# A change to a kernel

A Trainium2 kernel in Tile for eight cores. Each change is traced through the code before it is run; then its result is given, and at the end why.

## The inputs

From the reference program:

~~~python
kernel_name = 'mk_hybrid_d1_jaxref_r8_5ee010'
~~~

The reference program's inputs, by name, type and shape, before any split over the cores:

~~~text
L0_attn_a_tokens: bfloat16 [8, 256, 128]
L0_attn_a_Wq: bfloat16 [128, 256]
L0_attn_a_Wkv: bfloat16 [128, 1280]
L0_attn_a_Wout: bfloat16 [1024, 128]
L0_attn_b_W: bfloat16 [32, 128]
L0_attn_b_b: bfloat16 [32]
L0_ffn_gate_w: bfloat16 [32, 128]
L0_ffn_expert_gate: bfloat16 [32, 64, 128]
L0_ffn_expert_up: bfloat16 [32, 64, 128]
L0_ffn_expert_down: bfloat16 [32, 128, 64]
L0_ffn_shared_gate_w: bfloat16 [64, 128]
L0_ffn_shared_up_w: bfloat16 [64, 128]
L0_ffn_shared_down_w: bfloat16 [128, 64]
~~~

## The kernel

This version passes the check below.

~~~python
import numpy as np
import concourse.bass as bass
import concourse.tile as tile
from concourse import mybir
A = mybir.AluOpType
F = mybir.ActivationFunctionType
X = mybir.AxisListType.X
bf = mybir.dt.bfloat16
h16 = mybir.dt.float16
f32 = mybir.dt.float32
def input_shard_spec():
    return {"L0_attn_a_tokens": (("core_a", "core_b", "hbm"), None, None)}
C_ID, C_NAT, C_64, C_Z, C_ONE, C_END = 32, 192, 200, 202, 362, 490
def _consts():
    p = np.arange(128)
    c = np.zeros((128, C_END))
    c[:, C_ID:C_ID + 128] = np.eye(128)
    c[:, C_NAT:C_NAT + 8] = p[:, None] // 16 == np.arange(8)[None, :]
    c[:, C_64:C_64 + 2] = p[:, None] // 64 == np.arange(2)[None, :]
    for d in range(32):
        c[d, C_Z + d + 31] = 1.0
    c[:, C_ONE:C_ONE + 128] = 1.0
    return c.astype(np.float16)
class Plan:
    def __init__(self, nbanks):
        self.ops, self.wr, self.nb = [], {}, nbanks
        self.phys = {}
    def op(self, eng, dur, fn, r=(), w=(), banks=(), keep=0, bias=0.0):
        deps = set()
        for t in r:
            assert t in self.wr, t
            deps |= set(self.wr[t])
        i = len(self.ops)
        for t in w:
            self.wr.setdefault(t, []).append(i)
        self.ops.append(dict(i=i, eng=eng, dur=dur, fn=fn, deps=deps, banks=tuple(banks), keep=keep, bias=bias))
        return i
    def avail(self, tok, t):
        i = self.op("EXT", 0.0, None, w=[tok])
        self.ops[i]["at"] = t
    def lat(self, a, b):
        if a == "EXT":
            return 0.0
        v = {"PE": 0.20, "DVE": 0.127, "ACT": 0.15, "POOL": 0.09}[a]
        if a == b == "PE":
            return 0.0
        if a == b == "ACT":
            return 0.2
        return v + (0.07 if b == "PE" else 0.0)
    def run(self):
        ops, n = self.ops, len(self.ops)
        succ = [[] for _ in range(n)]
        for o in ops:
            for d in o["deps"]:
                succ[d].append(o["i"])
        tail = [0.0] * n
        for o in reversed(ops):
            i = o["i"]
            tail[i] = o["dur"] + max([tail[j] + self.lat(o["eng"], ops[j]["eng"]) for j in succ[i]], default=0.0)
        users = {}
        for o in ops:
            for b in o["banks"]:
                users.setdefault(b, []).append(o["i"])
        fin = {o["i"]: o["at"] for o in ops if o["eng"] == "EXT"}
        engf = {}
        pend = [o for o in ops if o["eng"] != "EXT"]
        slot = {}
        free = [0.0] * self.nb
        left = {b: len(u) for b, u in users.items()}
        bend = {b: 0.0 for b in users}
        order = []
        while pend:
            cand = {}
            for o in pend:
                if any(d not in fin for d in o["deps"]):
                    continue
                s = engf.get(o["eng"], 0.0)
                for d in o["deps"]:
                    s = max(s, fin[d] + self.lat(ops[d]["eng"], o["eng"]))
                new = [b for b in o["banks"] if b not in slot]
                if new:
                    fs = sorted(f for f in free if f is not None)
                    if len(fs) < len(new) + o["keep"]:
                        continue
                    s = max(s, fs[len(new) - 1])
                    if o["keep"] and fs[len(new) + o["keep"] - 1] > s + 0.5:
                        s = fs[len(new) + o["keep"] - 1] - 0.5
                cand.setdefault(o["eng"], []).append((s, tail[o["i"]] + o["bias"], o))
            assert cand, ("stuck", [k for k in slot if left[k]])
            best = None
            for e, l in cand.items():
                m = min(c[0] for c in l)
                c = max((c for c in l if c[0] <= m + (0.12 if e != "PE" else 0.06)), key=lambda c: c[1])
                if best is None or c[0] < best[0]:
                    best = c
            s, _, o = best
            pend.remove(o)
            for b in o["banks"]:
                if b not in slot:
                    k = min((f, j) for j, f in enumerate(free) if f is not None)[1]
                    slot[b], free[k] = k, None
                    self.phys[b] = k
            f = s + o["dur"]
            fin[o["i"]] = f
            engf[o["eng"]] = f
            for b in o["banks"]:
                left[b] -= 1
                bend[b] = max(bend[b], f + 0.2)
                if left[b] == 0:
                    free[slot[b]] = bend[b]
            order.append((s, o))
        self.order = order
        return max(fin.values())
def kernel(tc, ins, outs):
    nc = tc.nc
    V, S, P, T = nc.vector, nc.scalar, nc.gpsimd, nc.tensor
    out = outs[0]
    I = {k.replace("L0_", ""): v for k, v in ins.items()}
    ctab = nc.inline_tensor(_consts(), name="ctab")
    with tc.sbuf_pool(name="cst", bufs=1) as cp, tc.psum_pool(name="ps", bufs=1) as pp:
        nm_ = [0]
        def sb(shape, dt, name="t"):
            nm_[0] += 1
            return cp.tile(shape, dt, name="%s_%d" % (name, nm_[0]))
        bk = [pp.tile([128, 512], f32, name="bank%d" % i) for i in range(8)]
        pl = Plan(8)
        def B(b, dt=f32):
            a = bk[pl.phys[b]][:]
            return a if dt == f32 else a.bitcast(dt)
        epst = sb([128, 1], f32, "eps")
        V.memset(epst[:], 1e-5)
        dum = sb([128, 1], f32, "dum")
        S.activation(out=dum[:], in_=epst[:], func=F.Sqrt)
        xb = sb([128, 2, 128], bf, "xb")
        nc.sync.dma_start(out=xb[:], in_=I["attn_a_tokens"][0, :, :].rearrange("(t p) d -> p t d", p=128))
        wkvd = I["attn_a_Wkv"][:, :].rearrange("d (h c) -> d h c", c=80)
        wk = sb([128, 16, 16], bf, "wk")
        nc.scalar.dma_start(out=wk[:], in_=wkvd[:, :, 0:16])
        cst = sb([128, C_END], h16, "cst")
        nc.sync.dma_start(out=cst[:], in_=ctab[:, :])
        wv = sb([128, 1024], bf, "wv")
        nc.scalar.dma_start(out=wv[:].rearrange("d (h c) -> d h c", c=64), in_=wkvd[:, :, 16:80])
        wq = sb([128, 256], bf, "wq")
        nc.sync.dma_start(out=wq[:], in_=I["attn_a_Wq"][:, :])
        gT = sb([128, 32], bf, "gT")
        nc.sync.dma_start_transpose(out=gT[:], in_=I["ffn_gate_w"][:, :])
        egT = sb([128, 17, 128], bf, "egT")
        euT = sb([128, 17, 128], bf, "euT")
        edT = sb([128, 17, 128], bf, "edT")
        V.memset(egT[:, 16, 64:128], 0.0)
        V.memset(euT[:, 16, 64:128], 0.0)
        eg = I["ffn_expert_gate"][:, :, :].rearrange("e i d -> (e i) d")
        eu = I["ffn_expert_up"][:, :, :].rearrange("e i d -> (e i) d")
        edd = I["ffn_expert_down"]
        nc.sync.dma_start_transpose(out=egT[:, 0:16, :], in_=eg)
        nc.sync.dma_start_transpose(out=euT[:, 0:16, :], in_=eu)
        wo = sb([128, 8, 128], bf, "wo")
        nc.scalar.dma_start(out=wo[:], in_=I["attn_a_Wout"][:, :].rearrange("(a p) d -> p a d", p=128))
        nc.sync.dma_start_transpose(out=egT[:, 16, 0:64], in_=I["ffn_shared_gate_w"][:, :])
        nc.sync.dma_start_transpose(out=euT[:, 16, 0:64], in_=I["ffn_shared_up_w"][:, :])
        ed = sb([128, 34, 64], bf, "ed")
        V.memset(ed[:, 33, :], 0.0)
        nc.scalar.dma_start(out=ed[:, 0:32, :], in_=edd[:, :, :].rearrange("e d i -> d e i"))
        nc.sync.dma_start(out=ed[:, 32, :], in_=I["ffn_shared_down_w"][:, :])
        nc.sync.dma_start_transpose(out=edT[:], in_=ed[:].rearrange("p e i -> p (e i)"))
        wbT = sb([128, 32], bf, "wbT")
        nc.sync.dma_start_transpose(out=wbT[:], in_=I["attn_b_W"][:, :])
        bb = sb([1, 32], bf, "bb")
        nc.sync.dma_start(out=bb[:], in_=I["attn_b_b"][:].unsqueeze(0))
        ident = cst[:, C_ID:C_ID + 128]
        sel_nat = cst[:, C_NAT:C_NAT + 8]
        sel64 = cst[:, C_64:C_64 + 2]
        zsh = cst[0:32, C_Z:C_Z + 160]
        ones1 = cst[0:1, C_ONE:C_ONE + 128]
        ones = cst[:, C_ONE:C_ONE + 128]
        mh = sb([128, 16], f32, "mh")
        V.memset(mh[:], -0.5)
        wk2 = sb([128, 2, 2, 8, 16], bf, "wk2")
        V.memset(wk2[:], 0.0)
        wn0 = {}
        for key in [(tt, ph) for ph in "fg" for tt in (1, 0)]:
            wn0[key] = sb([128, 128], h16, "wnp")
            V.memset(wn0[key][:], 0.0)
        ysel = sb([128, 32, 64], h16, "ysel")
        id32 = sb([128, 128], f32, "id32")
        gc = sb([128, 32], f32, "gc")
        for tok, t in (("xb", 2.4), ("wk", 3.6), ("cst", 3.3), ("wq", 4.2), ("wv", 5.5), ("gT", 7.0), ("wo", 11.0),
                       ("egT", 9.0), ("euT", 11.0), ("sgu", 12.0), ("edT", 16.0), ("wbT", 17.0), ("bb", 17.0)):
            pl.avail(tok, t)
        def ps(n):
            return 0.066 + n * 0.00105
        def s16(n):
            return 0.068 + n * 0.00052
        def ac(n):
            return 0.052 + n * 0.000832
        def po(n):
            return 0.14 + n * 0.0019
        op = pl.op
        def dve(dur, fn, r=(), w=(), banks=(), **k):
            return op("DVE", dur, fn, r, w, banks, **k)
        def act(dur, fn, r=(), w=(), banks=(), **k):
            return op("ACT", dur, fn, r, w, banks, **k)
        def pool(dur, fn, r=(), w=(), banks=(), **k):
            return op("POOL", dur, fn, r, w, banks, **k)
        def pe(dur, fn, r=(), w=(), banks=(), **k):
            return op("PE", dur, fn, r, w, banks, **k)
        wkvv = wk[:].rearrange("p (t l) c -> p t l c", t=2)
        for t in range(2):
            def f(t=t):
                for par in range(2):
                    P.tensor_copy(out=wk2[:, t, par, par::2, :], in_=wkvv[:, t, par::2, :])
            pool(0.36, f, ["wk"], [("wk2", t)])
        pool(4.1, lambda: P.tensor_copy(out=ysel[:], in_=cst[:, C_ID:C_ID + 32].unsqueeze(2).to_broadcast([128, 32, 64])),
             ["cst"], ["ysel"], bias=-5)
        pool(0.4, lambda: P.tensor_copy(out=id32[:], in_=ident), ["cst"], ["id32"], bias=-5)
        pe(0.1, lambda: T.matmul(B("gm")[:, 0:32], lhsT=ones, rhs=gT[:], start=True, stop=True), ["cst", "gT"], ["gm"], ["gm"])
        dve(0.1, lambda: V.scalar_tensor_tensor(out=gc[:], in0=B("gm")[:, 0:32], scalar=-1.0 / 128, in1=gT[:],
                                                op0=A.mult, op1=A.add), ["gm"], ["gc"], ["gm"])
        pool(0.25, lambda: P.tensor_scalar(out=wbT[:], in0=wbT[:], scalar1=0.5, scalar2=None, op0=A.mult), ["wbT"], ["wbT2"])
        pool(0.25, lambda: P.tensor_scalar(out=bb[:], in0=bb[:], scalar1=0.5, scalar2=None, op0=A.mult), ["bb"], ["bb2"])
        st0, mv0 = sb([128, 2, 6], f32), sb([128, 2, 2], f32)
        sd0, rs0 = sb([128, 2], f32), sb([128, 2], f32)
        xna = [sb([128, 128], h16, "xna") for _ in range(2)]
        xnT = sb([128, 256], h16, "xnT")
        for tt in range(2):
            dve(0.202, lambda tt=tt: V.bn_stats(out=st0[:, tt, :], in_=xb[:, tt, :]), ["xb"], [("st0", tt)])
            dve(0.075, lambda tt=tt: V.bn_aggr(out=mv0[:, tt, :], in_=st0[:, tt, :].unsqueeze(1)), [("st0", tt)], ["mv0"])
        act(0.19, lambda: S.activation(out=sd0[:], in_=mv0[:, :, 1], func=F.Sqrt, bias=epst[:]), ["mv0"], ["sd0"])
        dve(0.08, lambda: V.reciprocal(out=rs0[:], in_=sd0[:]), ["sd0"], ["rs0"])
        for tt in range(2):
            dve(0.223, lambda tt=tt: V.tensor_scalar(out=xna[tt][:], in0=xb[:, tt, :], scalar1=mv0[:, tt, 0:1],
                                                     scalar2=rs0[:, tt:tt + 1], op0=A.subtract, op1=A.mult),
                ["rs0"], [("xna", tt)])
            pe(0.11, lambda tt=tt: T.transpose(B("xnT", h16)[:, tt * 128:(tt + 1) * 128], xna[tt][:], ident),
               [("xna", tt), "cst"], ["xnTp"], ["xnT"])
        dve(0.2, lambda: V.tensor_copy(out=xnT[:], in_=B("xnT", h16)[:, 0:256]), ["xnTp"], ["xnT"], ["xnT"])
        qsb, ksb = sb([128, 2, 256], h16, "qsb"), sb([128, 2, 2, 256], h16, "ksb")
        sqk, sqq, vsq = sb([128, 2, 2, 256], bf, "sqk"), sb([128, 2, 256], bf, "sqq"), sb([128, 8, 256], bf, "vsq")
        def f():
            for t in range(2):
                T.matmul(B("q")[:, t * 256:(t + 1) * 256], lhsT=wq[:, t * 128:(t + 1) * 128], rhs=xnT[:], start=True, stop=True)
        pe(0.43, f, ["xnT", "wq"], ["qp"], ["q"])
        act(ac(512), lambda: S.copy(out=qsb[:].rearrange("p t n -> p (t n)"), in_=B("q")), ["qp"], ["q"], ["q"])
        pool(po(512), lambda: P.tensor_tensor(out=sqq[:], in0=qsb[:], in1=qsb[:], op=A.mult), ["q"], ["sqq"])
        for t in range(2):
            def f(t=t):
                for par in range(2):
                    T.matmul(B(("k", t))[:, par * 256:(par + 1) * 256], lhsT=wk2[:, t, par, :, :].rearrange("p l c -> p (l c)"),
                             rhs=xnT[:], start=True, stop=True)
            pe(0.43, f, ["xnT", ("wk2", t)], [("kp", t)], [("k", t)])
            dve(ps(512), lambda t=t: V.tensor_copy(out=ksb[:, t, :, :].rearrange("p a n -> p (a n)"), in_=B(("k", t))),
                [("kp", t)], [("k", t)], [("k", t)])
            dve(s16(512), lambda t=t: V.tensor_tensor(out=sqk[:, t, :, :], in0=ksb[:, t, :, :], in1=ksb[:, t, :, :], op=A.mult),
                [("k", t)], [("sqk", t)])
        for m in range(4):
            def f(m=m):
                for j in range(2):
                    mm = m * 2 + j
                    T.matmul(B(("vT", m))[:, j * 256:(j + 1) * 256], lhsT=wv[:, mm * 128:(mm + 1) * 128], rhs=xnT[:],
                             start=True, stop=True)
            pe(0.3, f, ["xnT", "wv"], [("vTp", m)], [("vT", m)])
            act(ac(512), lambda m=m: S.activation(out=vsq[:, 2 * m:2 * m + 2, :].rearrange("p m n -> p (m n)"),
                                                  in_=B(("vT", m)), func=F.Square), [("vTp", m)], [("vsq", m)], [("vT", m)])
        def f():
            for tt in range(2):
                for t in range(2):
                    o = tt * 16 + t * 8
                    for par in range(2):
                        T.matmul(B("kst")[:, o:o + 8], lhsT=sqk[:, t, par, tt * 128:(tt + 1) * 128], rhs=sel_nat,
                                 start=par == 0, stop=par == 1)
        pe(0.3, f, [("sqk", 0), ("sqk", 1)], ["kst"], ["kst"])
        for m in range(4):
            def f(m=m):
                for tt in range(2):
                    for j in range(2):
                        o = tt * 16 + (2 * m + j) * 2
                        T.matmul(B("vst")[:, o:o + 2], lhsT=vsq[:, 2 * m + j, tt * 128:(tt + 1) * 128], rhs=sel64,
                                 start=True, stop=True)
            pe(0.15, f, [("vsq", m)], ["vst"], ["vst"])
        ck, cv, cc = (sb([128, 32], f32) for _ in range(3))
        dve(0.1, lambda: V.tensor_scalar(out=ck[:], in0=B("kst")[:, 0:32], scalar1=1e-24, scalar2=None, op0=A.max),
            ["kst"], ["ck"], ["kst"])
        act(0.08, lambda: S.activation(out=cv[:], in_=B("vst")[:, 0:32], func=F.Sqrt), ["vst"], ["cv"], ["vst"])
        act(1.4, lambda: S.activation(out=dum[:], in_=cv[:, 0:1], func=F.Silu), ["cv"], ["silu"])
        dve(0.1, lambda: V.scalar_tensor_tensor(out=cc[:], in0=cv[:], scalar=1e-12, in1=ck[:], op0=A.max, op1=A.mult),
            ["cv", "ck"], ["cc0"])
        dve(0.27, lambda: V.reciprocal(out=cc[:], in_=cc[:]), ["cc0"], ["cc"])
        vh = sb([128, 2, 16, 64], bf, "vh")
        for hf in range(2):
            for jt in range(2):
                pe(0.43, lambda jt=jt, hf=hf: T.matmul(B(("vp", jt, hf)), lhsT=xnT[:, jt * 128:(jt + 1) * 128],
                                                       rhs=wv[:, hf * 512:(hf + 1) * 512], start=True, stop=True),
                   ["xnT", "wv", "cv"], [("vpp", jt, hf)], [("vp", jt, hf)])
                dve(ps(512), lambda jt=jt, hf=hf: V.tensor_tensor(
                    out=vh[:, jt, hf * 8:hf * 8 + 8, :], in0=B(("vp", jt, hf)).rearrange("p (h v) -> p h v", v=64),
                    in1=cc[:, jt * 16 + hf * 8:jt * 16 + hf * 8 + 8].unsqueeze(2).to_broadcast([128, 8, 64]), op=A.mult),
                    [("vpp", jt, hf), "cc"], [("vh", hf)], [("vp", jt, hf)])
        qn2, qn4 = sb([128, 32], f32), sb([128, 32], f32)
        def f():
            for tt in range(2):
                for t in range(2):
                    o = tt * 16 + t * 8
                    T.matmul(B("qst")[:, o:o + 8], lhsT=sqq[:, t, tt * 128:(tt + 1) * 128], rhs=sel_nat, start=True, stop=True)
        pe(0.15, f, ["sqq"], ["qst"], ["qst"])
        dve(0.1, lambda: V.tensor_scalar(out=qn2[:], in0=B("qst")[:, 0:32], scalar1=1e-24, scalar2=None, op0=A.max),
            ["qst"], ["qn20"], ["qst"])
        dve(0.27, lambda: V.reciprocal(out=qn2[:], in_=qn2[:]), ["qn20"], ["qn2"])
        dve(0.1, lambda: V.tensor_tensor(out=qn4[:], in0=qn2[:], in1=qn2[:], op=A.mult), ["qn2"], ["qn4"])
        def attn(tt, ci):
            ts_ = slice(tt * 128, (tt + 1) * 128)
            on = []
            for t in range(2):
                for gp in range(2):
                    K = ("sim", tt, t, gp)
                    def f(t=t, gp=gp, K=K):
                        for par in range(2):
                            for jt in range(2):
                                for s in range(2):
                                    g = gp * 2 + s
                                    o = (par * 2 + jt) * 128
                                    T.matmul(B(K + (s,))[:, o:o + 128],
                                             lhsT=ksb[32 * g:32 * g + 32, t, par, jt * 128:(jt + 1) * 128],
                                             rhs=qsb[32 * g:32 * g + 32, t, ts_], start=True, stop=True,
                                             tile_position=(32 * g, 0))
                    pe(0.5, f, ["q", ("k", t)], [K], [K + (0,), K + (1,)], keep=1)
                    for s in range(2):
                        at, a2 = sb([128, 512], h16, "at"), sb([128, 512], bf, "a2")
                        act(ac(512), lambda at=at, K=K, s=s: S.activation(out=at[:], in_=B(K + (s,)), func=F.Relu),
                            [K], [("at",) + K + (s,)], [K + (s,)])
                        def f(eng, at=at, a2=a2):
                            eng.tensor_tensor(out=a2[:], in0=at[:], in1=at[:], op=A.mult)
                        ci[0] += 1
                        if ci[0] % 4 == 2:
                            pool(po(512), lambda f=f: f(P), [("at",) + K + (s,)], [("a2",) + K + (s,)])
                        else:
                            dve(s16(512), lambda f=f: f(V), [("at",) + K + (s,)], [("a2",) + K + (s,)])
                        g = gp * 2 + s
                        ob = ("ops", tt, t)
                        def f(g=g, t=t, a2=a2, ob=ob):
                            a2v = a2[:].rearrange("p (a j i) -> p a j i", a=2, j=2)
                            for jt in range(2):
                                for par in range(2):
                                    T.matmul(B(ob)[par * 64:(par + 1) * 64, g * 128:(g + 1) * 128],
                                             lhsT=vh[:, jt, t * 8 + 2 * g + par, :], rhs=a2v[:, par, jt, :],
                                             start=jt == 0, stop=jt == 1, tile_position=(0, 64 * par))
                        pe(0.25, f, [("a2",) + K + (s,), ("vh", t)], [ob], [ob])
                ob = ("ops", tt, t)
                N = ("nrm", tt, t)
                osb, osq, onn = sb([128, 512], bf, "osb"), sb([128, 512], bf, "osq"), sb([128, 512], h16, "on")
                z, rn, n, u, th = (sb([128, 8], f32) for _ in range(5))
                rr = sb([128, 8], bf)
                o = tt * 16 + t * 8
                act(ac(512), lambda osb=osb, ob=ob: S.copy(out=osb[:], in_=B(ob)), [ob], [N + ("osb",)], [ob])
                dve(s16(512), lambda osb=osb, osq=osq: V.tensor_tensor(out=osq[:], in0=osb[:], in1=osb[:], op=A.mult),
                    [N + ("osb",)], [N + ("osq",)])
                def f(N=N, osq=osq):
                    for g in range(4):
                        T.matmul(B(N)[:, g * 2:g * 2 + 2], lhsT=osq[:, g * 128:(g + 1) * 128], rhs=sel64, start=True, stop=True)
                pe(0.15, f, [N + ("osq",)], [N + ("st",)], [N])
                dve(0.08, lambda N=N, z=z, o=o: V.tensor_tensor(out=z[:], in0=B(N)[:, 0:8], in1=qn4[:, o:o + 8], op=A.mult),
                    [N + ("st",), "qn4"], [N + ("z0",)], [N])
                dve(0.08, lambda z=z: V.tensor_scalar(out=z[:], in0=z[:], scalar1=1e-24, scalar2=None, op0=A.max),
                    [N + ("z0",)], [N + ("z",)])
                pool(1.62, lambda z=z, rn=rn: P.tensor_tensor(out=rn[:], in0=z[:], in1=mh[:, 0:8], op=A.pow),
                     [N + ("z",)], [N + ("rn",)])
                dve(0.08, lambda z=z, rn=rn, n=n: V.tensor_tensor(out=n[:], in0=z[:], in1=rn[:], op=A.mult),
                    [N + ("rn",)], [N + ("n",)])
                pool(0.16, lambda u=u, rn=rn, o=o: P.tensor_tensor(out=u[:], in0=rn[:], in1=qn2[:, o:o + 8], op=A.mult),
                     [N + ("rn",)], [N + ("u",)])
                act(0.1, lambda th=th, n=n: S.activation(out=th[:], in_=n[:], func=F.Tanh), [N + ("n",), "silu"], [N + ("th",)])
                dve(0.08, lambda rr=rr, th=th, u=u: V.tensor_tensor(out=rr[:], in0=th[:], in1=u[:], op=A.mult),
                    [N + ("th",), N + ("u",)], [N + ("r",)])
                E = ("ex", tt, t)
                def f(E=E, rr=rr):
                    for g in range(4):
                        for s in range(2):
                            T.matmul(B(E)[s * 64:(s + 1) * 64, g * 128:(g + 1) * 128],
                                     lhsT=rr[:, g * 2 + s:g * 2 + s + 1].to_broadcast([128, 64]),
                                     rhs=ident, start=True, stop=True, tile_position=(0, 64 * s))
                pe(0.3, f, [N + ("r",)], [E], [E])
                dve(ps(512), lambda E=E, onn=onn, osb=osb: V.tensor_tensor(out=onn[:], in0=osb[:], in1=B(E), op=A.mult),
                    [E], [("on", tt, t)], [E])
                on.append(onn)
            W = ("wo", tt)
            for t in range(2):
                def f(t=t, W=W):
                    for p in range(4):
                        T.matmul(B(W)[:, 0:128], lhsT=on[t][:, p * 128:p * 128 + 128], rhs=wo[:, t * 4 + p, :],
                                 start=t == 0 and p == 0, stop=t == 1 and p == 3)
                pe(0.3, f, [("on", tt, t), "wo"] + ([W + (0,)] if t else []), [W + (t,)], [W])
            x1 = sb([128, 128], f32, "x1")
            dve(0.2, lambda: V.tensor_tensor(out=x1[:], in0=B(W)[:, 0:128], in1=xb[:, tt, :], op=A.add),
                [W + (1,)], [("x1", tt)], [W])
            return x1
        def ln(x, xt, key):
            st, mv, ve, rs = sb([128, 6], f32), sb([128, 2], f32), sb([128, 1], f32), sb([128, 1], f32)
            xn, xT = sb([128, 128], h16, "xn"), sb([128, 128], h16, "xT")
            k = lambda s: (s,) + key
            dve(0.2, lambda: V.bn_stats(out=st[:], in_=x[:]), [xt], [k("lst")])
            dve(0.075, lambda: V.bn_aggr(out=mv[:], in_=st[:].unsqueeze(1)), [k("lst")], [k("mv")])
            dve(0.07, lambda: V.tensor_scalar(out=ve[:], in0=mv[:, 1:2], scalar1=1e-5, scalar2=None, op0=A.add), [k("mv")], [k("ve")])
            pool(0.505, lambda: P.tensor_tensor(out=rs[:], in0=ve[:], in1=mh[:, 0:1], op=A.pow), [k("ve")], [k("rs")])
            dve(0.256, lambda: V.tensor_scalar(out=xn[:], in0=x[:], scalar1=mv[:, 0:1], scalar2=rs[:], op0=A.subtract, op1=A.mult),
                [k("rs")], [k("xn")])
            pe(0.11, lambda: T.transpose(B(k("xnp"), h16)[:, 0:128], xn[:], ident), [k("xn")], [k("xnp")], [k("xnp")])
            dve(0.13, lambda: V.tensor_copy(out=xT[:], in_=B(k("xnp"), h16)[:, 0:128]), [k("xnp")], [k("xT")], [k("xnp")])
            return rs, xn, xT
        def ffn(tt, ph, x, xt, dst, dt_):
            key = (tt, ph)
            k = lambda s: (s,) + key
            rs, xn, xT = ln(x, xt, key)
            xT32 = sb([128, 128], f32, "xT32")
            pe(0.25, lambda: T.transpose(B(k("tx"))[:, 0:128], x[:], id32[:]), [xt, "id32"], [k("tx")], [k("tx")])
            act(ac(128), lambda: S.copy(out=xT32[:], in_=B(k("tx"))[:, 0:128]), [k("tx")], [k("xT32")], [k("tx")])
            pe(0.3, lambda: T.matmul(B(k("lg"))[:, 0:32], lhsT=xT32[:], rhs=gc[:], start=True, stop=True),
               [k("xT32"), "gc"], [k("lg")], [k("lg")])
            rh, th, th1, gs, gtop, t8 = sb([128, 1], f32), sb([128, 32], f32), sb([128, 32], f32), sb([128, 8], f32), sb([128, 8], f32), sb([128, 8], f32)
            mk, ws = sb([128, 8, 4], f32), sb([128, 1], f32)
            wn, wnT = wn0[key], sb([128, 128], h16, "wnT")
            mkf = mk[:].rearrange("p g k -> p (g k)")
            pool(0.175, lambda: P.tensor_scalar(out=rh[:], in0=rs[:], scalar1=0.5, scalar2=None, op0=A.mult), [k("rs")], [k("rh")])
            act(0.17, lambda: S.activation(out=th[:], in_=B(k("lg"))[:, 0:32], func=F.Tanh, scale=rh[:]),
                [k("lg"), k("rh")], [k("th")], [k("lg")])
            pool(0.25, lambda: P.tensor_scalar(out=th1[:], in0=th[:], scalar1=1.0, scalar2=None, op0=A.add), [k("th")], [k("th1")])
            dve(0.1, lambda: V.tensor_reduce(out=gs[:], in_=th[:].rearrange("p (g k) -> p g k", k=4), axis=X, op=A.add),
                [k("th")], [k("gs")])
            dve(0.08, lambda: V.max(out=gtop[:], in_=gs[:]), [k("gs")], [k("gtop")])
            dve(0.163, lambda: V.scalar_tensor_tensor(
                out=mk[:], in0=gs[:].unsqueeze(2).to_broadcast([128, 8, 4]), scalar=gtop[:, 3:4],
                in1=th1[:].rearrange("p (g k) -> p g k", k=4), op0=A.is_ge, op1=A.mult), [k("gtop"), k("th1")], [k("mk")])
            dve(0.1, lambda: V.max(out=t8[:], in_=mkf), [k("mk")], [k("t8")])
            dve(0.163, lambda: V.scalar_tensor_tensor(out=wn[:, 0:32], in0=mkf, scalar=t8[:, 7:8], in1=mkf, op0=A.is_ge,
                                                      op1=A.mult, accum_out=ws[:]), [k("t8")], [k("wn")])
            pe(0.11, lambda: T.transpose(B(k("wnp"), h16)[:, 0:128], wn[:], ident), [k("wn")], [k("wnp")], [k("wnp")])
            act(ac(128), lambda: S.copy(out=wnT[:], in_=B(k("wnp"), h16)[:, 0:128]), [k("wnp")], [k("wnT")], [k("wnp")])
            dve(0.07, lambda: V.tensor_scalar(out=ws[:], in0=ws[:], scalar1=2e-12, scalar2=None, op0=A.max), [k("wn")], [k("ws0")])
            dve(0.075, lambda: V.reciprocal(out=ws[:], in_=ws[:]), [k("ws0")], [k("ws")])
            ssg, hsh, xs = sb([128, 128], h16), sb([128, 128], h16), sb([128, 128], f32)
            def f():
                T.matmul(B(k("sh"))[:, 0:128], lhsT=egT[:, 16, :], rhs=xT[:], start=True, stop=True)
                T.matmul(B(k("sh"))[:, 128:256], lhsT=euT[:, 16, :], rhs=xT[:], start=True, stop=True)
            pe(0.2, f, [k("xT"), "sgu"], [k("sh")], [k("sh")])
            act(ac(128), lambda: S.activation(out=ssg[:], in_=B(k("sh"))[:, 0:128], func=F.Silu), [k("sh")], [k("ssg")], [k("sh")])
            dve(ps(128), lambda: V.tensor_tensor(out=hsh[:], in0=ssg[:], in1=B(k("sh"))[:, 128:256], op=A.mult),
                [k("ssg")], [k("hsh")], [k("sh")])
            pe(0.1, lambda: T.matmul(B(k("sh"))[:, 256:384], lhsT=hsh[:], rhs=edT[:, 16, :], start=True, stop=True),
               [k("hsh"), "edT"], [k("sho")], [k("sh")])
            dve(ps(128), lambda: V.tensor_tensor(out=xs[:], in0=B(k("sh"))[:, 256:384], in1=x[:], op=A.add),
                [k("sho"), xt], [k("xs")], [k("sh")])
            cnt = [0]
            for u in range(4):
                G, U, W = (q + key + (u,) for q in (("G",), ("U",), ("we",)))
                sg, hu, wsb, h = (sb([128, 512], h16, q) for q in ("sg", "hu", "wsb", "h"))
                def f(wT, b, u=u):
                    for j in range(4):
                        T.matmul(B(b)[:, j * 128:(j + 1) * 128], lhsT=wT[:, u * 4 + j, :], rhs=xT[:], start=True, stop=True)
                pe(0.35, lambda f=f, G=G: f(egT, G), [k("xT"), "egT"], [G], [G], keep=2)
                pe(0.35, lambda f=f, U=U: f(euT, U), [k("xT"), "euT"], [U], [U], keep=1)
                act(ac(512), lambda G=G, sg=sg: S.activation(out=sg[:], in_=B(G), func=F.Silu), [G, "silu"], [G + ("s",)], [G])
                dve(ps(512), lambda U=U, sg=sg, hu=hu: V.tensor_tensor(out=hu[:], in0=sg[:], in1=B(U), op=A.mult),
                    [G + ("s",), U], [U + ("h",)], [U])
                def f(u=u, W=W):
                    for j in range(4):
                        p = u * 4 + j
                        T.matmul(B(W)[:, j * 128:(j + 1) * 128],
                                 lhsT=ysel[:, 2 * p:2 * p + 2, :].rearrange("p e i -> p (e i)"), rhs=wnT[:], start=True, stop=True)
                pe(0.35, f, [k("wnT"), "ysel"], [W], [W], keep=1)
                act(ac(512), lambda W=W, wsb=wsb: S.copy(out=wsb[:], in_=B(W)), [W], [W + ("s",)], [W])
                if u < 2:
                    pool(po(512), lambda h=h, hu=hu, wsb=wsb: P.tensor_tensor(out=h[:], in0=hu[:], in1=wsb[:], op=A.mult),
                         [U + ("h",), W + ("s",)], [("h",) + key + (u,)])
                else:
                    dve(s16(512), lambda h=h, hu=hu, wsb=wsb: V.tensor_tensor(out=h[:], in0=hu[:], in1=wsb[:], op=A.mult),
                        [U + ("h",), W + ("s",)], [("h",) + key + (u,)])
                def f(u=u, h=h):
                    for j in range(4):
                        T.matmul(B(k("acc"))[:, 0:128], lhsT=h[:, j * 128:(j + 1) * 128], rhs=edT[:, u * 4 + j, :],
                                 start=cnt[0] == 0, stop=cnt[0] == 15)
                        cnt[0] += 1
                pe(0.3, f, [("h",) + key + (u,), "edT"], [k("acc")], [k("acc")])
            y = dst
            dve(0.263, lambda: V.scalar_tensor_tensor(out=y, in0=B(k("acc"))[:, 0:128], scalar=ws[:], in1=xs[:],
                                                      op0=A.mult, op1=A.add), [k("acc"), k("ws"), k("xs")], [dt_], [k("acc")])
        xnb = {}
        def attnb(tt, x, xt):
            key = (tt, "b")
            k = lambda s: (s,) + key
            rs, xn, xT = ln(x, xt, key)
            xnb[tt] = xn
            def f():
                T.matmul(B(k("lg"))[:, 0:32], lhsT=ones1, rhs=bb[:], start=True, stop=False)
                T.matmul(B(k("lg"))[:, 0:32], lhsT=xT[:], rhs=wbT[:], start=False, stop=True)
            pe(0.15, f, [k("xT"), "bb2", "wbT2"], [k("lg")], [k("lg")])
            nm, es = sb([128, 1], f32), sb([128, 1], f32)
            th, q = sb([128, 32], f32), sb([128, 32], f32)
            e, eTs, cs, xw = sb([128, 32], h16), sb([32, 128], h16), sb([64, 128], h16), sb([64, 512], h16)
            dve(0.1, lambda: V.tensor_reduce(out=nm[:], in_=B(k("lg"))[:, 0:32], axis=X, op=A.max, negate=True),
                [k("lg")], [k("nm")], [k("lg")])
            act(0.12, lambda: S.activation(out=th[:], in_=B(k("lg"))[:, 0:32], func=F.Tanh, bias=nm[:]), [k("nm"), "silu"], [k("th")],
                [k("lg")])
            dve(0.085, lambda: V.tensor_scalar(out=q[:], in0=th[:], scalar1=-1.0, scalar2=1.0, op0=A.mult, op1=A.add),
                [k("th")], [k("q0")])
            dve(0.27, lambda: V.reciprocal(out=q[:], in_=q[:]), [k("q0")], [k("q")])
            dve(0.1, lambda: V.scalar_tensor_tensor(out=e[:], in0=th[:], scalar=1.0, in1=q[:], op0=A.add, op1=A.mult,
                                                    accum_out=es[:]), [k("q")], [k("e")])
            dve(0.075, lambda: V.reciprocal(out=es[:], in_=es[:]), [k("e")], [k("es")])
            def f():
                for a in range(4):
                    more = a == 3 and tt == 0
                    T.matmul(B(k("xw"))[0:64, a * 128:(a + 1) * 128], lhsT=cst[:, C_ID + 32 * a:C_ID + 32 * a + 64], rhs=xn[:],
                             start=True, stop=not more)
                    if more:
                        T.matmul(B(k("xw"))[0:64, a * 128:(a + 1) * 128], lhsT=cst[:, 0:64], rhs=xnb[1][:],
                                 start=False, stop=True)
            pe(0.4, f, [k("xn")] + ([("xn", 1, "b")] if tt == 0 else []), [k("xwp")], [k("xw")])
            act(ac(512), lambda: S.copy(out=xw[:], in_=B(k("xw"))[0:64, :]), [k("xwp")], [k("xw")], [k("xw")])
            pe(0.1, lambda: T.transpose(B(k("eT"), h16)[0:32, 0:128], e[:], ident), [k("e")], [k("eT")], [k("eT")])
            dve(0.13, lambda: V.tensor_copy(out=eTs[:], in_=B(k("eT"), h16)[0:32, 0:128]), [k("eT")], [k("eTs")], [k("eT")])
            def f():
                ev = eTs[:].rearrange("p (a i) -> p a i", i=32)
                cv_ = B(k("cp"))[:, 0:128].rearrange("p (a i) -> p a i", i=32)
                for i in range(32):
                    T.matmul(cv_[:, :, i], lhsT=zsh[:, 31 - i:31 - i + 128], rhs=ev[:, :, i], start=True, stop=True)
            pe(0.9, f, [k("eTs")], [k("cp")], [k("cp")])
            dve(0.2, lambda: V.tensor_copy(out=cs[:], in_=B(k("cp"))[0:64, 0:128]), [k("cp")], [k("cs")], [k("cp")])
            def f():
                for a in range(4):
                    T.matmul(B(k("mx"))[32 * a:32 * a + 32, 0:128], lhsT=cs[:, 32 * a:32 * a + 32],
                             rhs=xw[:, 128 * a:128 * a + 128], start=True, stop=True, tile_position=(0, 32 * a))
            pe(0.15, f, [k("cs"), k("xw")], [k("mx")], [k("mx")])
            y = sb([128, 128], f32, "x3")
            dve(0.263, lambda: V.scalar_tensor_tensor(out=y[:], in0=B(k("mx"))[:, 0:128], scalar=es[:], in1=x[:],
                                                      op0=A.mult, op1=A.add), [k("mx"), k("es")], [("x3", tt)], [k("mx")])
            return y
        ci = [0]
        x1 = {tt: attn(tt, ci) for tt in (1, 0)}
        x2 = {tt: sb([128, 128], f32, "x2") for tt in (1, 0)}
        for tt in (1, 0):
            ffn(tt, "f", x1[tt], ("x1", tt), x2[tt][:], ("x2", tt))
        x3 = {}
        for tt in (1, 0):
            x3[tt] = attnb(tt, x2[tt], ("x2", tt))
        mine = sb([128, 2, 128], bf, "mine")
        for tt in (1, 0):
            ffn(tt, "g", x3[tt], ("x3", tt), mine[:, tt, :], ("mine", tt))
        every = {tt: sb([128, 8, 128], bf, "every") for tt in (1, 0)}
        ov = out[:, :, :].rearrange("r (t p) d -> p t r d", p=128)
        def send(tt):
            with tc.collective(replica_groups=[list(range(8))], shared_outs=[every[tt][:]], sems=1) as cl:
                (recv,) = cl.sems
                cl.remote_dma_broadcast_einops(every[tt][:], mine[:, tt, :], remote_sem=recv, repeat="R p f -> S p R f")
                cl.wait_inc(recv, 16, acquire=[every[tt][:]])
            nc.sync.dma_start(out=ov[:, tt, :, :], in_=every[tt][:])
        for tt in (1, 0):
            pool(0.3, lambda tt=tt: send(tt), [("mine", tt)], [("sent", tt)])
        pl.run()
        ET = mybir.EngineType
        with tc.manual_schedule(engines={ET.PE, ET.Activation, ET.DVE, ET.Pool}):
            for _, o in pl.order:
                o["fn"]()
~~~

## The check

Each version is built for the chip and then run in the instruction-level simulator with its race detector on. The run must end, and the outputs must be finite and agree with the reference within bounds. A version can fail by a data race, a semaphore race, a deadlock, NaN or inf, wrong values, a read of memory that it has not written, or a refusal by the build. The simulator fills memory that was never written with NaN and refuses most reads of bytes that still belong to an earlier tile. Tile gives a tile its slot at its first write; tiles of one tag take their slots in the order in which the code first writes them, while other ready work may be reordered; a deadlock over slots is found when the kernel is built.

## Change 1, to the kernel above

~~~diff
--- before.py
+++ after.py
@@ -144,29 +144,29 @@
         nc.sync.dma_start(out=wq[:], in_=I["attn_a_Wq"][:, :])
         gT = sb([128, 32], bf, "gT")
         nc.sync.dma_start_transpose(out=gT[:], in_=I["ffn_gate_w"][:, :])
-        egT = sb([128, 17, 128], bf, "egT")
-        euT = sb([128, 17, 128], bf, "euT")
+        egT = sb([128, 17, 2, 64], bf, "egT")
+        euT = sb([128, 17, 2, 64], bf, "euT")
         edT = sb([128, 17, 128], bf, "edT")
-        V.memset(egT[:, 16, 64:128], 0.0)
-        V.memset(euT[:, 16, 64:128], 0.0)
+        V.memset(egT[:, 16, 1, :], 0.0)
+        V.memset(euT[:, 16, 1, :], 0.0)
+        V.memset(edT[64:128, 16, :], 0.0)
         eg = I["ffn_expert_gate"][:, :, :].rearrange("e i d -> (e i) d")
         eu = I["ffn_expert_up"][:, :, :].rearrange("e i d -> (e i) d")
-        edd = I["ffn_expert_down"]
-        nc.sync.dma_start_transpose(out=egT[:, 0:16, :], in_=eg)
-        nc.sync.dma_start_transpose(out=euT[:, 0:16, :], in_=eu)
+        edd = I["ffn_expert_down"][:, :, :].rearrange("e d i -> (e d) i")
+        for h in range(2):
+            nc.sync.dma_start_transpose(out=egT[:, 0:16, h, :], in_=eg[h * 1024:(h + 1) * 1024, :])
+            nc.sync.dma_start_transpose(out=euT[:, 0:16, h, :], in_=eu[h * 1024:(h + 1) * 1024, :])
         wo = sb([128, 8, 128], bf, "wo")
         nc.scalar.dma_start(out=wo[:], in_=I["attn_a_Wout"][:, :].rearrange("(a p) d -> p a d", p=128))
-        nc.sync.dma_start_transpose(out=egT[:, 16, 0:64], in_=I["ffn_shared_gate_w"][:, :])
-        nc.sync.dma_start_transpose(out=euT[:, 16, 0:64], in_=I["ffn_shared_up_w"][:, :])
-        ed = sb([128, 34, 64], bf, "ed")
-        V.memset(ed[:, 33, :], 0.0)
-        nc.scalar.dma_start(out=ed[:, 0:32, :], in_=edd[:, :, :].rearrange("e d i -> d e i"))
-        nc.sync.dma_start(out=ed[:, 32, :], in_=I["ffn_shared_down_w"][:, :])
-        nc.sync.dma_start_transpose(out=edT[:], in_=ed[:].rearrange("p e i -> p (e i)"))
+        nc.sync.dma_start_transpose(out=egT[:, 16, 0, :], in_=I["ffn_shared_gate_w"][:, :])
+        nc.sync.dma_start_transpose(out=euT[:, 16, 0, :], in_=I["ffn_shared_up_w"][:, :])
+        for h in range(2):
+            nc.sync.dma_start_transpose(out=edT[h * 64:(h + 1) * 64, 0:16, :], in_=edd[h * 2048:(h + 1) * 2048, :])
+        nc.sync.dma_start_transpose(out=edT[0:64, 16, :], in_=I["ffn_shared_down_w"][:, :])
         wbT = sb([128, 32], bf, "wbT")
         nc.sync.dma_start_transpose(out=wbT[:], in_=I["attn_b_W"][:, :])
         bb = sb([1, 32], bf, "bb")
-        nc.sync.dma_start(out=bb[:], in_=I["attn_b_b"][:].unsqueeze(0))
+        nc.scalar.dma_start(out=bb[:], in_=I["attn_b_b"][:].unsqueeze(0))
         ident = cst[:, C_ID:C_ID + 128]
         sel_nat = cst[:, C_NAT:C_NAT + 8]
         sel64 = cst[:, C_64:C_64 + 2]
@@ -181,7 +181,7 @@
         for key in [(tt, ph) for ph in "fg" for tt in (1, 0)]:
             wn0[key] = sb([128, 128], h16, "wnp")
             V.memset(wn0[key][:], 0.0)
-        ysel = sb([128, 32, 64], h16, "ysel")
+        ysel = sb([128, 16, 2, 64], h16, "ysel")
         id32 = sb([128, 128], f32, "id32")
         gc = sb([128, 32], f32, "gc")
         for tok, t in (("xb", 2.4), ("wk", 3.6), ("cst", 3.3), ("wq", 4.2), ("wv", 5.5), ("gT", 7.0), ("wo", 11.0),
@@ -210,8 +210,10 @@
                 for par in range(2):
                     P.tensor_copy(out=wk2[:, t, par, par::2, :], in_=wkvv[:, t, par::2, :])
             pool(0.36, f, ["wk"], [("wk2", t)])
-        pool(4.1, lambda: P.tensor_copy(out=ysel[:], in_=cst[:, C_ID:C_ID + 32].unsqueeze(2).to_broadcast([128, 32, 64])),
-             ["cst"], ["ysel"], bias=-5)
+        for h in range(2):
+            pool(0.95, lambda h=h: P.tensor_copy(
+                out=ysel[:, :, h, :], in_=cst[:, C_ID + 16 * h:C_ID + 16 * h + 16].unsqueeze(2).to_broadcast([128, 16, 64])),
+                ["cst", ("wk2", 0), ("wk2", 1)], ["ysel"], bias=-5)
         pool(0.4, lambda: P.tensor_copy(out=id32[:], in_=ident), ["cst"], ["id32"], bias=-5)
         pe(0.1, lambda: T.matmul(B("gm")[:, 0:32], lhsT=ones, rhs=gT[:], start=True, stop=True), ["cst", "gT"], ["gm"], ["gm"])
         dve(0.1, lambda: V.scalar_tensor_tensor(out=gc[:], in0=B("gm")[:, 0:32], scalar=-1.0 / 128, in1=gT[:],
@@ -437,8 +439,8 @@
             dve(0.075, lambda: V.reciprocal(out=ws[:], in_=ws[:]), [k("ws0")], [k("ws")])
             ssg, hsh, xs = sb([128, 128], h16), sb([128, 128], h16), sb([128, 128], f32)
             def f():
-                T.matmul(B(k("sh"))[:, 0:128], lhsT=egT[:, 16, :], rhs=xT[:], start=True, stop=True)
-                T.matmul(B(k("sh"))[:, 128:256], lhsT=euT[:, 16, :], rhs=xT[:], start=True, stop=True)
+                T.matmul(B(k("sh"))[:, 0:128], lhsT=egT[:, 16, :, :].rearrange("p h i -> p (h i)"), rhs=xT[:], start=True, stop=True)
+                T.matmul(B(k("sh"))[:, 128:256], lhsT=euT[:, 16, :, :].rearrange("p h i -> p (h i)"), rhs=xT[:], start=True, stop=True)
             pe(0.2, f, [k("xT"), "sgu"], [k("sh")], [k("sh")])
             act(ac(128), lambda: S.activation(out=ssg[:], in_=B(k("sh"))[:, 0:128], func=F.Silu), [k("sh")], [k("ssg")], [k("sh")])
             dve(ps(128), lambda: V.tensor_tensor(out=hsh[:], in0=ssg[:], in1=B(k("sh"))[:, 128:256], op=A.mult),
@@ -453,7 +455,7 @@
                 sg, hu, wsb, h = (sb([128, 512], h16, q) for q in ("sg", "hu", "wsb", "h"))
                 def f(wT, b, u=u):
                     for j in range(4):
-                        T.matmul(B(b)[:, j * 128:(j + 1) * 128], lhsT=wT[:, u * 4 + j, :], rhs=xT[:], start=True, stop=True)
+                        T.matmul(B(b)[:, j * 128:(j + 1) * 128], lhsT=wT[:, u * 4 + j, :, :].rearrange("p h i -> p (h i)"), rhs=xT[:], start=True, stop=True)
                 pe(0.35, lambda f=f, G=G: f(egT, G), [k("xT"), "egT"], [G], [G], keep=2)
                 pe(0.35, lambda f=f, U=U: f(euT, U), [k("xT"), "euT"], [U], [U], keep=1)
                 act(ac(512), lambda G=G, sg=sg: S.activation(out=sg[:], in_=B(G), func=F.Silu), [G, "silu"], [G + ("s",)], [G])
@@ -463,7 +465,7 @@
                     for j in range(4):
                         p = u * 4 + j
                         T.matmul(B(W)[:, j * 128:(j + 1) * 128],
-                                 lhsT=ysel[:, 2 * p:2 * p + 2, :].rearrange("p e i -> p (e i)"), rhs=wnT[:], start=True, stop=True)
+                                 lhsT=ysel[:, p, :, :].rearrange("p e i -> p (e i)"), rhs=wnT[:], start=True, stop=True)
                 pe(0.35, f, [k("wnT"), "ysel"], [W], [W], keep=1)
                 act(ac(512), lambda W=W, wsb=wsb: S.copy(out=wsb[:], in_=B(W)), [W], [W + ("s",)], [W])
                 if u < 2:
~~~

### Trace

1. Hunks in order.
 - Hunk 1 reshapes `egT`/`euT` to `[128, 17, 2, 64]` and adds a memset on `edT[64:128, 16, :]`. It splits the gate and up transposes in two, drops `ed`, transposes the down weights straight from DRAM, and moves `bb` to the scalar queue.
 - Hunk 2 reshapes `ysel` to `[128, 16, 2, 64]`.
 - Hunk 3 splits the Pool copy into `ysel` in two and adds the `wk2` tokens as dependencies.
 - Hunks 4 and 5 flatten the last two dims of `egT`/`euT` for the matmuls.
 - Hunk 6 indexes `ysel[:, p, :, :]`.
 PSUM tiles, their tags and collective semaphores are untouched.

2. Space. `egT` keeps 17·128·2 = 4352 bytes per partition, and `euT` and `ysel` also keep their sizes. `ed` (34·64·2 = 4352 bytes) goes. The total falls, so nothing can overflow because of this change.

3. Expert order in `egT`. The old block p held experts 2p and 2p+1. Now `eg[h * 1024:(h + 1) * 1024, :]` has 1024/64 = 16 experts. For h=0, row r is expert r//64, so `egT[d, p, 0, i]` is gate of expert p. For h=1 it is expert 16+p. At p=0 the pair is (0, 16), at p=7 it is (7, 23), and at p=15 it is (15, 31). `euT` follows the same lines, so gate and up agree.

4. Does the down weight use that pairing? `edd` is `"e d i -> (e d) i"`, 4096 rows of 64. The half `edd[h * 2048:(h + 1) * 2048, :]` holds 16 experts of 128 rows. Its transpose is `[64, 2048]`, laid into `edT[h * 64:(h + 1) * 64, 0:16, :]`, so `edT[64h+i, p, d]` = down[16h+p, d, i]. The matmul output from `egT[:, p, :, :]` flattened as `(h i)` has row 64h+i. The contraction in `rhs=edT[:, u * 4 + j, :]` therefore meets the right rows.

5. Does the routing weight match? `ysel[:, :, h, :]` takes columns `C_ID + 16 * h` up to 16 more of the identity. Thus `ysel[q, p, h, i]` is 1 only where q = 16h+p. For p=3 the matmul spreads weight row 3 over output rows 0–63 and row 19 over rows 64–127. That is the same pairing. All three permutations agree, and the sum over p does not depend on order.

6. Is every byte written before it is read? Block 16 of `egT` gets `[:, 16, 0, :]` by transpose and `[:, 16, 1, :]` by memset. `edT` block 16 gets partitions 0–63 from `ffn_shared_down_w` ([128, 64] gives [64, 128]) and 64–127 from the memset. Blocks 0–15 get both halves by the h loop. Rows 64–127 of `hsh` are Silu(0)·0 = 0, meeting zeros. No byte is left unwritten.

7. Do the transposes race? All `dma_start_transpose` calls stay on `nc.sync`, one descriptor stream. The Trainium skill names corruption between two streams, and the scalar queue still carries only plain copies. `bb` moves to it as a plain copy; its reader, the Pool multiply by 0.5, has its wait from tile tracking, not from the queue. The old chain through `ed` (memset and two DMAs, then a transpose) disappears with its only reader, so no wait is owed.

8. The new destinations are less regular. `egT[:, 0:16, h, :]` is `[128, 16, 64]` with row step 128, so it cannot merge to one run. Would the transpose refuse it? The Trainium skill asks for an SBUF destination, 2-byte dtype, a multiple of 16 partitions and 32-byte alignment. The offset h·64·2 = 128 bytes is aligned, and each run is 128 bytes. The page gives no contiguity condition on the free side. The builder's own check on shape is not printed.

9. The source of the down transpose is only 64 columns wide, where the passing code had at least 128 everywhere. The Trainium skill says DRAM inputs with a free dim under 128 can fall back to a rearranged access pattern, slow but working. By count, that would be 2048·64 = 131072 elements; over 64 partitions and k = 16 it is 8192 descriptors per engine plus one, under 65,535. The destination at partition 64 advances through dim 0 only, so no later dim steps a partition. Slow arrival alters time, not values, since PE waits on the tile.

10. Engine legality of the rest. The `V.memset` on `edT[64:128, 16, :]` starts at partition 64, bf16 in SBUF. The Pool copies read `cst` [128, 16] with a zero-step broadcast and write fp16 with step 128; both are SBUF. The flattening `"p h i -> p (h i)"` covers adjacent dims with strides 64 and 1, giving a dense 128-column stationary operand.

11. The planner. `("wk2", 0)` and `("wk2", 1)` are written by Pool ops created just above, so `assert t in self.wr` holds. Both `ysel` ops append to the same token, and readers depend on both. They use no bank and depend only on earlier Pool ops, so no cycle arises. The shorter 0.95 estimate alters the order. A bank is still handed on only when `left[b] == 0`, and `order` is issued in that sequence, so sharing stays sequential. Could the greedy run hit the `"stuck"` assert? Its bank rules (`keep`) are unchanged; the Pool shift comes early, around `sqq`, and FFN work comes much later. A stall there is not excluded by arithmetic, but no line points to one.

12. Weighing. Layouts agree across gate, up, down and routing, every byte is covered, and the one transpose stream remains. The riskiest new access is the transpose of 64-column DRAM rows into `edT[64:128, 0:16, :]`. The stated alignment, dtype and partition rules close it, with the strided `egT` halves next. A refusal of one of these by the build is the likeliest failure; a pass is the forecast.

Verdict before the run: it passes the check (chance of passing: 71 in 100).

### Result

The version was refused by the build.

~~~text
AssertionError: DMA transpose output [[2176, 128], [128, 16], [1, 64]] ([step, size] per dimension) must address, in order, exactly what the instruction writes: on each of 128 partitions, 1 run(s) of 1024 consecutive elements, one per 128 source columns. Each run starts 128 elements after the one before: the output's middle step rounded toward 0 to a multiple of 16, or 0 with no middle dimension or one of size 1. A contiguous [128, 1, 1024] output always matches.
~~~

## Trying a fix

Step 8 found the fault: its `egT[:, 0:16, h, :]` is the message's `[[2176, 128], [128, 16], [1, 64]]`, 16 runs of 64, while the source's 128 columns demand 1 run of 1024. `euT` slips alike; both need dense halves, pairs joined at the matmul.

~~~diff
--- before.py
+++ after.py
@@ -145,9 +145,9 @@
         gT = sb([128, 32], bf, "gT")
         nc.sync.dma_start_transpose(out=gT[:], in_=I["ffn_gate_w"][:, :])
-        egT = sb([128, 17, 2, 64], bf, "egT")
-        euT = sb([128, 17, 2, 64], bf, "euT")
+        egT = sb([128, 34, 64], bf, "egT")
+        euT = sb([128, 34, 64], bf, "euT")
         edT = sb([128, 17, 128], bf, "edT")
-        V.memset(egT[:, 16, 1, :], 0.0)
-        V.memset(euT[:, 16, 1, :], 0.0)
+        V.memset(egT[:, 33, :], 0.0)
+        V.memset(euT[:, 33, :], 0.0)
         V.memset(edT[64:128, 16, :], 0.0)
         eg = I["ffn_expert_gate"][:, :, :].rearrange("e i d -> (e i) d")
@@ -155,10 +155,10 @@
         edd = I["ffn_expert_down"][:, :, :].rearrange("e d i -> (e d) i")
         for h in range(2):
-            nc.sync.dma_start_transpose(out=egT[:, 0:16, h, :], in_=eg[h * 1024:(h + 1) * 1024, :])
-            nc.sync.dma_start_transpose(out=euT[:, 0:16, h, :], in_=eu[h * 1024:(h + 1) * 1024, :])
+            nc.sync.dma_start_transpose(out=egT[:, h * 16:(h + 1) * 16, :], in_=eg[h * 1024:(h + 1) * 1024, :])
+            nc.sync.dma_start_transpose(out=euT[:, h * 16:(h + 1) * 16, :], in_=eu[h * 1024:(h + 1) * 1024, :])
         wo = sb([128, 8, 128], bf, "wo")
         nc.scalar.dma_start(out=wo[:], in_=I["attn_a_Wout"][:, :].rearrange("(a p) d -> p a d", p=128))
-        nc.sync.dma_start_transpose(out=egT[:, 16, 0, :], in_=I["ffn_shared_gate_w"][:, :])
-        nc.sync.dma_start_transpose(out=euT[:, 16, 0, :], in_=I["ffn_shared_up_w"][:, :])
+        nc.sync.dma_start_transpose(out=egT[:, 32, :], in_=I["ffn_shared_gate_w"][:, :])
+        nc.sync.dma_start_transpose(out=euT[:, 32, :], in_=I["ffn_shared_up_w"][:, :])
         for h in range(2):
             nc.sync.dma_start_transpose(out=edT[h * 64:(h + 1) * 64, 0:16, :], in_=edd[h * 2048:(h + 1) * 2048, :])
@@ -440,6 +440,6 @@
             ssg, hsh, xs = sb([128, 128], h16), sb([128, 128], h16), sb([128, 128], f32)
             def f():
-                T.matmul(B(k("sh"))[:, 0:128], lhsT=egT[:, 16, :, :].rearrange("p h i -> p (h i)"), rhs=xT[:], start=True, stop=True)
-                T.matmul(B(k("sh"))[:, 128:256], lhsT=euT[:, 16, :, :].rearrange("p h i -> p (h i)"), rhs=xT[:], start=True, stop=True)
+                T.matmul(B(k("sh"))[:, 0:128], lhsT=egT[:, 32:34, :].rearrange("p h i -> p (h i)"), rhs=xT[:], start=True, stop=True)
+                T.matmul(B(k("sh"))[:, 128:256], lhsT=euT[:, 32:34, :].rearrange("p h i -> p (h i)"), rhs=xT[:], start=True, stop=True)
             pe(0.2, f, [k("xT"), "sgu"], [k("sh")], [k("sh")])
             act(ac(128), lambda: S.activation(out=ssg[:], in_=B(k("sh"))[:, 0:128], func=F.Silu), [k("sh")], [k("ssg")], [k("sh")])
@@ -456,5 +456,7 @@
                 def f(wT, b, u=u):
                     for j in range(4):
-                        T.matmul(B(b)[:, j * 128:(j + 1) * 128], lhsT=wT[:, u * 4 + j, :, :].rearrange("p h i -> p (h i)"), rhs=xT[:], start=True, stop=True)
+                        for a in range(2):
+                            T.matmul(B(b)[a * 64:(a + 1) * 64, j * 128:(j + 1) * 128], lhsT=wT[:, a * 16 + u * 4 + j, :],
+                                     rhs=xT[:], start=True, stop=True, tile_position=(0, 64 * a))
                 pe(0.35, lambda f=f, G=G: f(egT, G), [k("xT"), "egT"], [G], [G], keep=2)
                 pe(0.35, lambda f=f, U=U: f(euT, U), [k("xT"), "euT"], [U], [U], keep=1)
~~~

Each gate or up half now fills 16·64 = 1024 adjacent elements, the one run demanded. Two 64-column matmuls put expert p on PSUM rows 0–63 and expert 16+p on rows 64–127, the form that `attn` already uses, so `ysel` and `edT` still match. The tile sizes are unchanged. The refusal came before the down transposes were reached; their 64-column sources may be refused next, and that is the main risk. Chance of passing: 57 in 100.

The patched version passed the check.

The run confirms the dense halves of `egT` and `euT`, the paired matmuls and the direct down transposes together, none of them alone and none on a chip. The patch cures the fault for the check. It gives up the single 128-column stationary operand: each gate or up group issues eight matmuls for four, with its planner estimate still 0.35. "Step 8 found the fault" is too strong: step 8 saw the gaps and let them pass.

## Why change 1 failed

A DMA transpose whose source has at least 16 rows and 128 columns writes, on each partition, one dense run per 128 source columns, as long as the source has rows. The rule comes from the build's message. A destination with gaps inside that run is refused, even when its element count is right. Before the change `egT[:, 0:16, :]` and the same slice of `euT` each took their whole source as one dense run of 2048.

On a chip. The build refuses this version, so no program exists and nothing reaches a chip.

The trace in hindsight. Step 8 met the refused operand and let it go. It saw that the destination "cannot merge to one run" and closed on "The page gives no contiguity condition on the free side", which does not settle what the instruction writes; it added that the builder's check is not printed. The printed shapes already gave the contrast. Every transpose destination in the passing kernel is contiguous on each partition (`egT[:, 0:16, :]`, `edT[:]`, `gT[:]` and the rest), and in the change the looped calls into `egT` and `euT` were the only ones with gaps; the looped `edT` destination is dense.

Step 12 inherited this. It ranked the 64-column source into `edT[64:128, 0:16, :]` first and the strided `egT` halves second, with "The stated alignment, dtype and partition rules close it". The ranking was the wrong way round: the patched version keeps that very transpose and passes. The slow fallback counted in step 9 is not shown by any run. Step 11 says that the `ysel` copies depend only on earlier Pool ops; they also read the token `"cst"`, an `EXT` entry, which has no part in the refusal. The pairing arithmetic in steps 3 to 5 stands, and the patched version still uses that pairing.

To carry over. When a change splits a DMA transpose or reshapes its destination, write out the output's steps and compare them with the runs that the instruction writes, for a source of at least 16 rows and 128 columns one per 128 source columns and each as long as the source has rows; alignment, dtype and partition count do not settle it.
